# A change to a kernel

A Trainium2 kernel in raw Bass. Each change is traced through the code before it is run; then its result is given, and at the end why.

## The reference

~~~python
import numpy as np
import jax
import jax.numpy as jnp
def _softmax(x, axis=-1):
    return jax.nn.softmax(x, axis=axis)
def _gelu(x):
    return jax.nn.gelu(x, approximate=True)
def _silu(x):
    return jax.nn.silu(x)
def _sigmoid(x):
    return jax.nn.sigmoid(x)
def _layernorm(x, axis=-1, eps=1e-05):
    m = jnp.mean(x, axis=axis, keepdims=True)
    v = jnp.var(x, axis=axis, keepdims=True)
    return (x - m) / jnp.sqrt(v + eps)
def _scatter_add(tgt, idx, src, axis=0):
    return tgt.at[idx].add(src)
def _segment_sum(src, seg, n):
    return jax.ops.segment_sum(src, seg, n)
kernel_name = 'mk_adaln_ffn_d1_seqx_r2_3c370b'
def setup_inputs(seed: int=0):
    np.random.seed(seed)
    _w = jnp.asarray
    def _rec_inputs():
        import jax
        import jax.numpy as jnp
        _rk = jax.random.key(seed)
        x = -0.0003929 + 0.9999 * jax.random.normal(jax.random.fold_in(_rk, 1), (128, 128, 512), jnp.float32)
        _lenS = 128 - jax.random.randint(jax.random.fold_in(_rk, 7), (128,), 0, max(1, 128 // 4) + 1, jnp.int32)
        _lenS2 = 128 - jax.random.randint(jax.random.fold_in(_rk, 8), (128,), 0, max(1, 128 // 4) + 1, jnp.int32)
        itok_B_0_63 = jax.random.randint(jax.random.fold_in(_rk, 11), (128,), 0, 64, jnp.int32)
        return (x, itok_B_0_63)
    x, itok_B_0_63 = _rec_inputs()
    def _L0_cond_setup():
        import jax, jax.numpy as jnp
        import numpy as np
        NUM_CATEGORIES = 64
        INPUT_DIM = 512
        HIDDEN_DIM = 512
        B = 128
        S = 64
        key = jax.random.key(seed)
        kx, kc, kw = jax.random.split(key, 3)
        x = jax.random.normal(kx, (B, S, INPUT_DIM), dtype=jnp.float32)
        cat_ids = jax.random.randint(kc, (B,), 0, NUM_CATEGORIES, dtype=jnp.int32)
        W = 0.02 * jax.random.normal(kw, (NUM_CATEGORIES, INPUT_DIM, HIDDEN_DIM), dtype=jnp.float32)
        b = jnp.zeros((NUM_CATEGORIES, HIDDEN_DIM), dtype=jnp.float32)
        return {'x': x, 'cat_ids': cat_ids, 'W': W, 'b': b}
    _L0_cond_all = _L0_cond_setup()
    _L0_cond_in = {k: v for k, v in _L0_cond_all.items() if k in ('W', 'b')}
    del _L0_cond_all
    def _L0_ffn_setup():
        import jax, jax.numpy as jnp
        import numpy as np
        EPS = 1e-08
        key = jax.random.key(seed)
        kx, kw = jax.random.split(key)
        x = jax.random.normal(kx, (8, 2048, 512), dtype=jnp.float32)
        weight = jax.random.normal(kw, (512, 512), dtype=jnp.float32) * (1.0 / np.sqrt(512))
        return {'x': x, 'weight': weight}
    _L0_ffn_all = _L0_ffn_setup()
    _L0_ffn_in = {k: v for k, v in _L0_ffn_all.items() if k in ('weight',)}
    del _L0_ffn_all
    return {'x': x, 'itok_B_0_63': itok_B_0_63, 'L0_cond_W': _L0_cond_in['W'], 'L0_cond_b': _L0_cond_in['b'], 'L0_ffn_weight': _L0_ffn_in['weight']}
def reference(x, itok_B_0_63, L0_cond_W, L0_cond_b, L0_ffn_weight):
    import jax
    import jax.numpy as jnp
    def _L0_cond_ref(x, cat_ids, W, b):
        import jax, jax.numpy as jnp
        import numpy as np
        NUM_CATEGORIES = 64
        INPUT_DIM = 512
        HIDDEN_DIM = 512
        B = 128
        S = 64
        selected_W = W[cat_ids]
        selected_b = b[cat_ids]
        out = jnp.einsum('bsd,bdh->bsh', x, selected_W) + selected_b[:, None, :]
        return out
    def _L0_ffn_ref(x, weight):
        import jax, jax.numpy as jnp
        import numpy as np
        EPS = 1e-08
        w_scale = jnp.mean(jnp.abs(weight)) + EPS
        u = weight / w_scale
        w_quant = u + jax.lax.stop_gradient(jnp.clip(jnp.round(u), -1.0, 1.0) - u)
        a_scale = jnp.max(jnp.abs(x), axis=-1, keepdims=True) + EPS
        z = jnp.clip(x / a_scale * 127.0, -128.0, 127.0)
        a_quant = z + jax.lax.stop_gradient(jnp.round(z) - z)
        y = jnp.einsum('bsi,oi->bso', a_quant, w_quant)
        y = y * (w_scale * a_scale / 127.0)
        return y
    x = x + _L0_ffn_ref(_L0_cond_ref(x, itok_B_0_63, L0_cond_W, L0_cond_b), L0_ffn_weight)
    return x
_drawn_inputs = setup_inputs
def setup_inputs(seed=0):
    import zlib
    import numpy as np
    out = dict(_drawn_inputs(seed))
    spreads = {'L0_cond_b': (0.0, 0.1)}
    factors = {}
    for name, (base, spread) in spreads.items():
        noise = np.random.default_rng([zlib.crc32(name.encode()), seed]).standard_normal(out[name].shape)
        drawn = base * np.exp(spread * noise) if base else spread * noise
        out[name] = jnp.asarray(drawn.astype(out[name].dtype))
    for name, factor in factors.items():
        out[name] = (out[name] * factor).astype(out[name].dtype)
    return out
~~~

## The kernel

This version passes the check below. Parts that the changes do not touch are left out, as marked.

~~~python
import concourse.bass as bass
from concourse import mybir
from contextlib import ExitStack
F32 = mybir.dt.float32
F32R = mybir.dt.float32r
BF16 = mybir.dt.bfloat16
I32 = mybir.dt.int32
I8 = mybir.dt.int8
ALU = mybir.AluOpType
ACT = mybir.ActivationFunctionType
AX = mybir.AxisListType
P = 128
EPS = 1e-8
LEVELS = 127.0
NEW, W_OFFSET, RAW_OFFSET, CATEGORY, XT_ELEMENT, ROWS_ELEMENT, COLUMNS = 0, 1, 2, 3, 4, 5, 8
SEED_OFFSET, HI_NEW, HI_OFFSET, HI_RAW, HI_OUT, HI_COLUMNS = 0, 1, 2, 3, 4, 8
CAT_COLUMNS = 4
def adaln_ffn(nc, x, x_t, itok, cond_wb, ffn_t, out):
    B, S, D = x.shape
    C, _, W_ROW = cond_wb.shape
    O, KD = D, D // P
    KH = ffn_t.shape[1] // O
    H, W_FREE = KH * P, KD * KH * P
    assert B == P and S == P and W_ROW == W_FREE + H
    U = 8
    W_RING, XT_RING, Q_RING, STAT_RING = 4, 4, 4, 4
    COND_BANKS, PS_RING = 4, 2
    LO_AHEAD, HI_AHEAD, W_AHEAD, XT_AHEAD, ROWS_AHEAD = 3, 4, 6, 5, 1
    X_AHEAD, SEED_AHEAD, T_BEHIND, Y_BEHIND, STORE_BEHIND = 2, 3, 2, 3, 4
    PIECES = 2
    PIECE = W_FREE // PIECES
    BUSY, BUSY_BEHIND = 20, 4
    ctx = ExitStack()
    with ctx:
        def sb(name, shape, dt=F32):
            return ctx.enter_context(nc.sbuf_tensor("sb_" + name, shape, dt))
        def sem(name):
            return ctx.enter_context(nc.semaphore(name))
        w_raw = sb("w_raw", [P, W_RING * W_ROW])
        w_hi = sb("w_hi", [P, W_RING * W_FREE], F32R)
        w_lo = sb("w_lo", [P, W_RING * W_FREE], F32R)
        x_rows = sb("x_rows", [P, U, D])
        xT_raw = sb("xT_raw", [P, XT_RING, D])
        xT_hi = sb("xT_hi", [P, XT_RING, D], F32R)
        xT_lo = sb("xT_lo", [P, XT_RING, D], F32R)
        a_rounded = sb("a_rounded", [P, Q_RING, H], I8)
        aT = sb("aT", [P, Q_RING, H], BF16)
        absmax = sb("absmax", [P, STAT_RING])
        a_step = sb("a_step", [P, STAT_RING])
        a_inv = sb("a_inv", [P, STAT_RING])
        y_scale = sb("y_scale", [P, STAT_RING])
        ident = sb("ident", [P, P])
        ones = sb("ones", [P, P])
        zeros = sb("zeros", [P, H], BF16)
        free_index = sb("free_index", [P, P])
        part_index = sb("part_index", [P, 1])
        cat_row_i = sb("cat_row_i", [P, B], I32)
        cat_col_i = sb("cat_col_i", [P, 1], I32)
        cat_row = sb("cat_row", [P, B])
# ... lines 60 to 77 left out
        cat_col_bf = sb("cat_col_bf", [P, 1], BF16)
        part_index_bf = sb("part_index_bf", [P, 1], BF16)
        n_cats_below = sb("n_cats_below", [P, 1], I32)
        slots = sb("slots", [P, 1], I32)
        w_offset_col = sb("w_offset_col", [P, 1], BF16)
        raw_offset_col = sb("raw_offset_col", [P, 1], BF16)
        table = sb("table", [1, B + W_AHEAD, COLUMNS], I32)
        act_table = sb("act_table", [1, B + HI_AHEAD + STORE_BEHIND, HI_COLUMNS], I32)
        ffn_raw = sb("ffn_raw", [P, KH * O])
        ffn_abs = sb("ffn_abs", [P, KH * O], BF16)
        ffn_sum = sb("ffn_sum", [P, 1])
        w_scale = sb("w_scale", [P, 1])
        w_step = sb("w_step", [P, 1])
        half_up = sb("half_up", [P, 1])
        half_down = sb("half_down", [P, 1])
        ffn_minus = sb("ffn_minus", [P, KH * O], BF16)
        ffnT = sb("ffnT", [P, KH, O], BF16)
        marks = sb("marks", [P, 1])
        def ps(name, dt=F32, n=512):
            return ctx.enter_context(nc.psum_tensor("ps_" + name, [P, n], dt))
        cond_ps = [ps(f"cond{n}") for n in range(COND_BANKS)]
        y_ps = [ps(f"y{n}") for n in range(PS_RING)]
        aT_ps = [ps(f"aT{n}") for n in range(PS_RING)]
        last_halves = (y_ps[(B - 1) % PS_RING], cond_ps[0])
        cat_row_loaded = sem("cat_row_loaded")
        cat_col_loaded = sem("cat_col_loaded")
        ffn_loaded = sem("ffn_loaded")
        w0_loaded = [sem(f"w0_loaded{k}") for k in range(KD)]
        bias0_loaded = sem("bias0_loaded")
        xT_loaded = [sem(f"xT_loaded{n}") for n in range(XT_RING)]
        rows_loaded = [sem(f"rows_loaded{n}") for n in range(U)]
        w_loaded = [sem(f"w_loaded{n}") for n in range(U)]
        w_half_loaded = [sem(f"w_half_loaded{n}") for n in range(U)]
        stored = [sem(f"stored{n}") for n in range(U)]
        consts_done = sem("consts_done")
        start_dve = sem("start_dve")
        first_cat_loaded = sem("first_cat_loaded")
        first_there = sem("first_there")
        next_there = sem("next_there")
        firsts_there = sem("firsts_there")
# ... lines 118 to 143 left out
        cond_mm_done = sem("cond_mm_done")
        absmax_done = sem("absmax_done")
        a_step_done = sem("a_step_done")
        a_inv_done = sem("a_inv_done")
        y_scale_done = sem("y_scale_done")
        a_rounded_done = sem("a_rounded_done")
        aT_done = sem("aT_done")
        aT_moved = sem("aT_moved")
        y_mm_done = sem("y_mm_done")
        y_done = sem("y_done")
        block = ctx.enter_context(nc.Block())
        def row_of(eng, step, first, n):
            _, values = nc.values_load_multi_w_load_instructions(
                table[0:1, bass.ds(step, 1), first:first + n].rearrange("a s c -> a (s c)"),
                engines=[eng.engine], skip_runtime_bounds_check_because=
                "the table's entries are clamped or ranks among 128 when it is computed")
            return values
        def bounded(eng, value, most):
            return nc.s_assert_within(value, 0, most, skip_runtime_bounds_check_because=
                                      "the table's entries are clamped categories, ranks and slots")
        def w_slot(eng, step):
            new, offset = row_of(eng, step, NEW, 2)
            return bounded(eng, new, 1), bounded(eng, offset, (W_RING - 1) * W_FREE)
        def w_raw_slot(eng, step):
            new, offset, raw = row_of(eng, step, NEW, 3)
            return (bounded(eng, new, 1), bounded(eng, offset, (W_RING - 1) * W_FREE),
                    bounded(eng, raw, (W_RING - 1) * W_ROW))
        def over_steps(eng, body):
            for u in range(U):
                body(0, u, True, False)
            with eng.Fori(1, B // U - 1) as group:
                r0 = eng.snap(group * U)
                for u in range(U):
                    body(r0, u, False, False)
            for u in range(U):
                body(B - U, u, False, True)
        def xT_landed(step, n):
            return (step - n) * (16 // XT_RING) + 16
        def rows_landed(step, n):
            return (step - n) * (16 // U) + 16
        def w_landed(step, n):
            return (step - n) * (16 // U) + (0 if n == 0 else 16)
        @block.sync
        def _(sp):
            sp.dma_start(first_cat_i[:, :], itok[0:1].rearrange("(a b) -> a b", a=1)).then_inc(first_cat_loaded, 16)
            sp.dma_start(cat_row_i[:, :], itok.rearrange("(a b) -> a b", a=1).to_broadcast([P, B])).then_inc(cat_row_loaded, 16)
            sp.dma_start(xT_raw[:, 0, :], x_t[0, :, :]).then_inc(xT_loaded[0], 16)
            sp.dma_start(cat_col_i[:, :], itok.rearrange("(p a) -> p a", a=1)).then_inc(cat_col_loaded, 16)
            def load_xT(element, n):
                sp.dma_start(xT_raw[:, n, :],
                             x_t[bass.ds(element, 1), :, :].rearrange("a p f -> (a p) f")).then_inc(xT_loaded[n], 16)
            def load_rows(element, n):
                sp.dma_start(x_rows[:, n, :],
                             x[bass.ds(element, 1), :, :].rearrange("a s d -> (a s) d")).then_inc(rows_loaded[n], 16)
            def load_w(new, _, raw, category, n, freed):
                new = bounded(sp, new, 1)
                raw = bounded(sp, raw, (W_RING - 1) * W_ROW)
                category = bounded(sp, category, C - 1)
                with sp.If(new > 0):
                    if freed is not None:
                        sp.wait_ge(w_lo_done, freed * PIECES)
                        sp.sem_inc(raw_freed, 1)
                        sp.wait_ge(bias_seeded, freed)
                    sp.dma_start(w_raw[:, bass.ds(raw, PIECE)],
                                 cond_wb[bass.ds(category, 1), :, 0:PIECE].rearrange("c p f -> (c p) f"),
                                 ).then_inc(w_half_loaded[n], 16)
                    sp.dma_start(w_raw[:, bass.ds(raw + PIECE, W_ROW - PIECE)],
                                 cond_wb[bass.ds(category, 1), :, PIECE:W_ROW].rearrange("c p f -> (c p) f"),
                                 ).then_inc(w_loaded[n], 16)
                with sp.Else():
                    sp.sem_inc(w_half_loaded[n], 16)
                    sp.sem_inc(w_loaded[n], 16)
# ... lines 216 to 224 left out
                         cond_wb[bass.ds(category, 1), :, W_FREE:W_ROW].rearrange("c p f -> (c p) f")).then_inc(bias0_loaded, 16)
            sp.wait_ge(next_there, 1)
            _, (element,) = nc.values_load_multi_w_load_instructions(
                next_element[0:1, 0:1], engines=[sp.engine], skip_runtime_bounds_check_because="an element among 128")
            load_xT(bounded(sp, element, B - 1), 1)
            sp.dma_start(ffn_raw[:, :], ffn_t[:, :]).then_inc(ffn_loaded, 16)
            sp.dma_start(x_rows[:, 0, :], x[0, :, :]).then_inc(rows_loaded[0], 16)
            def xT_of(row):
                (element,) = row_of(sp, row, XT_ELEMENT, 1)
                return bounded(sp, element, B - 1)
            sp.wait_ge(elements_done, 3)
            for step in range(2, XT_RING):
                load_xT(xT_of(step + W_AHEAD - XT_AHEAD), step)
            sp.wait_ge(table_done, 1)
            for step in range(1, W_RING):
                load_w(*row_of(sp, step, NEW, 4), step, None)
            for step in range(W_RING, W_AHEAD):
# ... lines 242 to 248 left out
                if ahead >= XT_RING:
                    sp.wait_ge(x_lo_done, ahead - XT_RING + 1)
                    load_xT(bounded(sp, row[XT_ELEMENT], B - 1), ahead % XT_RING)
            def body(r0, u, first, last):
                r = r0 + u
                row = row_of(sp, r + W_AHEAD, NEW, ROWS_ELEMENT + 1)
                if not last or u + XT_AHEAD < U:
                    sp.wait_ge(x_lo_done, r + XT_AHEAD - XT_RING + 1)
                    load_xT(bounded(sp, row[XT_ELEMENT], B - 1), (u + XT_AHEAD) % XT_RING)
                if not last or u + ROWS_AHEAD < U:
                    n = (u + ROWS_AHEAD) % U
                    if not first or u + ROWS_AHEAD >= U:
                        sp.wait_ge(stored[n], rows_landed(r + ROWS_AHEAD - U, n))
                    load_rows(bounded(sp, row[ROWS_ELEMENT], B - 1), n)
                if not last or u + W_AHEAD < U:
                    load_w(*row[0:4], (u + W_AHEAD) % U, r + W_AHEAD - W_RING)
            over_steps(sp, body)
            elements = []
            for step in range(B - STORE_BEHIND, B):
                _, (element,) = nc.values_load_multi_w_load_instructions(
                    act_table[0:1, step + HI_AHEAD + STORE_BEHIND:step + HI_AHEAD + STORE_BEHIND + 1,
                              HI_OUT:HI_OUT + 1].rearrange("a s c -> a (s c)"),
                    engines=[sp.engine], skip_runtime_bounds_check_because="an element among 128")
                elements.append(bounded(sp, element, B - 1))
            for step in range(B - STORE_BEHIND, B):
                element = elements[step - B + STORE_BEHIND]
                for half in range(2 if step == B - 1 else 1):
                    first, end = (half * O // 2, (half + 1) * O // 2) if step == B - 1 else (0, O)
                    sp.wait_ge(y_done, step + 1 + half)
                    sp.dma_start(out[bass.ds(element, 1), :, first:end].rearrange("a s o -> (a s) o"),
                                 x_rows[:, step % U, first:end]).then_inc(stored[step % U], 16)
            for n in range(U):
                sp.wait_ge(stored[n], 16 * (B // U) + (16 if n == U - 1 else 0))
        @block.gpsimd
        def _(pool):
            pool.memset(zeros[:, :], 0.0).then_inc(consts_done, 1)
            pool.iota(free_index[:, :], [[1, P]], base=0, channel_multiplier=0,
                      allow_small_or_imprecise_dtypes=True).then_inc(consts_done, 1)
            pool.iota(part_index[:, :], [[1, 1]], base=0, channel_multiplier=1,
                      allow_small_or_imprecise_dtypes=True).then_inc(consts_done, 1)
            pool.memset(ident[:, :], 1.0).then_inc(consts_done, 1)
            pool.wait_ge(consts_done, 4)
            pool.affine_select(out=ident[:, :], in_=ident[:, :], compare_op=ALU.is_equal, fill=0.0,
                               base=0, pattern=[[-1, P]], channel_multiplier=1).then_inc(consts_done, 1)
            pool.memset(table[:, :, :], 0).then_inc(consts_done, 1)
            pool.memset(act_table[:, :, :], 0).then_inc(consts_done, 1)
            pool.memset(ones[:, :], 1.0).then_inc(consts_done, 1)
            def split_x_high(step, n):
                m = n % XT_RING
                pool.wait_ge(xT_loaded[m], xT_landed(step, m))
                pool.sem_inc(x_taken, 1)
                pool.tensor_copy(xT_hi[:, m, :], xT_raw[:, m, :]).then_inc(x_hi_done, 1)
            def split_x_low(step, n):
                m = n % XT_RING
                pool.wait_ge(x_hi_done, step + 1)
                pool.tensor_tensor(xT_lo[:, m, :], xT_raw[:, m, :], xT_hi[:, m, :].bitcast(F32),
                                   ALU.subtract).then_inc(x_lo_done, 1)
            split_x_high(0, 0)
            split_x_low(0, 0)
            for k in range(0, KD, 2):
                pool.wait_ge(w0_hi_done, k + 1)
                pool.tensor_tensor(w_lo[:, k * H:(k + 1) * H], w_raw[:, k * H:(k + 1) * H],
                                   w_hi[:, k * H:(k + 1) * H].bitcast(F32), ALU.subtract).then_inc(w0_lo_pool_done, 1)
# ... lines 312 to 315 left out
            def body(r0, u, first, last):
                r = r0 + u
                pool.wait_ge(cond_mm_done, r + 1)
                if not last or u + X_AHEAD < U:
                    split_x_low(r + X_AHEAD, (u + X_AHEAD) % U)
                s = u % STAT_RING
                if first and u == 0:
                    pool.wait_ge(ffn_scaled, 1)
                pool.wait_ge(absmax_done, r + 1)
                pool.sem_inc(absmax_taken, 1)
                pool.tensor_scalar(y_scale[:, s:s + 1], absmax[:, s:s + 1], EPS, w_step[:, 0:1],
                                   ALU.add, ALU.mult).then_inc(y_scale_done, 1)
                if not last or u + X_AHEAD + 1 < U:
                    split_x_high(r + X_AHEAD + 1, (u + X_AHEAD + 1) % U)
            over_steps(pool, body)
        @block.scalar
        def _(act):
            def act_row(step):
                _, (seeded, new, offset, raw, element) = nc.values_load_multi_w_load_instructions(
                    act_table[0:1, bass.ds(step, 1), 0:HI_OUT + 1].rearrange("a s c -> a (s c)"),
                    engines=[act.engine], skip_runtime_bounds_check_because=
                    "the table's entries are flags, places in rings, and elements among 128, when it is computed")
                return (bounded(act, seeded, (W_RING - 1) * W_ROW), bounded(act, new, 1),
                        bounded(act, offset, (W_RING - 1) * W_FREE), bounded(act, raw, (W_RING - 1) * W_ROW),
                        bounded(act, element, B - 1))
            def seed(raw, n):
                act.activation(cond_ps[n % COND_BANKS][:, :], w_raw[:, bass.ds(raw + W_FREE, H)],
                               ACT.Copy).then_inc(bias_seeded, 1)
            def split_high(new, offset, raw, step, n):
                with act.If(new > 0):
                    for piece in range(PIECES):
                        act.wait_ge((w_half_loaded[n], w_loaded[n])[piece], w_landed(step, n))
                        at = offset + piece * PIECE
                        act.activation(w_hi[:, bass.ds(at, PIECE)], w_raw[:, bass.ds(raw + piece * PIECE, PIECE)],
                                       ACT.Copy).then_inc(w_hi_done, 1)
                with act.Else():
                    if type(step) is not int or step > 1:
                        act.wait_ge(w_hi_done, (step - 1) * PIECES)
                    act.sem_inc(w_hi_done, PIECES)
            act.wait_ge(consts_done, 1)
            act.activation(marks[:, 0:1], zeros[:, 0:1], ACT.Abs)
            def w0_high(k):
                act.wait_ge(w0_loaded[k], 16)
                act.activation(w_hi[:, k * H:(k + 1) * H], w_raw[:, k * H:(k + 1) * H],
                               ACT.Copy).then_inc(w0_hi_done, 1)
            for k in range(KD):
                w0_high(k)
            act.wait_ge(consts_done, 7)
            act.wait_ge(elements_mm_done, 1)
            for column, behind in ((XT_ELEMENT, W_AHEAD - XT_AHEAD), (ROWS_ELEMENT, W_AHEAD - ROWS_AHEAD)):
                act.activation(table[:, behind:behind + B, column], y_ps[1][0:1, 0:B],
                               ACT.Copy).then_inc(elements_done, 1)
            act.activation(act_table[:, HI_AHEAD + STORE_BEHIND:HI_AHEAD + STORE_BEHIND + B, HI_OUT], y_ps[1][0:1, 0:B],
                           ACT.Copy).then_inc(elements_done, 1)
            act.wait_ge(table_done, 1)
            for step in range(1, SEED_AHEAD):
# ... lines 372 to 374 left out
                if step == 1:
                    act.wait_ge(banks_opened, COND_BANKS - 2)
                    act.wait_ge(bias0_loaded, 16)
                seed(seeded, step)
# ... lines 379 to 381 left out
            act.activation(act_table[:, HI_AHEAD - SEED_AHEAD:HI_AHEAD - SEED_AHEAD + B, SEED_OFFSET], table[:, 0:B, RAW_OFFSET],
                           ACT.Copy).then_inc(act_table_done, 1)
            act.activation(act_table[:, 0:B, HI_NEW:HI_RAW + 1], table[:, 0:B, NEW:RAW_OFFSET + 1],
                           ACT.Copy).then_inc(act_table_done, 1)
            act.wait_ge(act_table_done, 2)
            for step in range(1, HI_AHEAD):
                _, new, offset, raw, _ = act_row(step)
                split_high(new, offset, raw, step, step)
            def store(element, step, n):
                act.wait_ge(y_done, step + 1)
                act.dma_start(out[bass.ds(element, 1), :, :].rearrange("a s o -> (a s) o"),
                              x_rows[:, n, :]).then_inc(stored[n], 16)
            def move(step, n, first):
                act.wait_ge(aT_done, step + 1)
                if not first or n >= Q_RING:
                    act.wait_ge(y_mm_done, step - Q_RING + 1)
                packed = aT_ps[n % PS_RING][:, 0:P].bitcast(I8)
                act.activation(aT[:, n % Q_RING, :].rearrange("p (k s) -> p k s", k=KH),
                               packed.rearrange("p (s k) -> p k s", k=KH), ACT.Copy).then_inc(aT_moved, 1)
            def body(r0, u, first, last):
                r = r0 + u
                seeded, new, offset, raw, element = act_row(r + HI_AHEAD)
                if not last or u + SEED_AHEAD < U:
                    n = (u + SEED_AHEAD) % U
                    act.wait_ge(w_loaded[n], w_landed(r + SEED_AHEAD, n))
                    if first and u + SEED_AHEAD == COND_BANKS - 1:
                        act.wait_ge(banks_opened, COND_BANKS - 1)
                    if not first or u + SEED_AHEAD >= COND_BANKS:
                        act.wait_ge(a_rounded_done, r + SEED_AHEAD - COND_BANKS + 1)
                    seed(seeded, n)
                if not first or u >= T_BEHIND:
                    move(r - T_BEHIND, (u - T_BEHIND) % U, first)
                if not first or u >= Q_RING:
                    act.wait_ge(aT_done, r - Q_RING + 1)
                act.wait_ge(a_inv_done, r + 1)
                act.activation(a_rounded[:, u % Q_RING, :], cond_ps[u % COND_BANKS][:, :], ACT.Copy,
                               scale=a_inv[:, u % STAT_RING:u % STAT_RING + 1]).then_inc(a_rounded_done, 1)
                if not first or u >= STORE_BEHIND:
                    store(element, r - STORE_BEHIND, (u - STORE_BEHIND) % U)
                if last and u == U - 1:
                    for n in range(U - T_BEHIND, U):
                        move(B - U + n, n, False)
                if not last or u + HI_AHEAD < U:
                    split_high(new, offset, raw, r + HI_AHEAD, (u + HI_AHEAD) % U)
            over_steps(act, body)
        @block.vector
        def _(dve):
            begun = [0]
            def begin(instruction):
                begun[0] += 1
                instruction.then_inc(start_dve, 1)
            def done():
                dve.wait_ge(start_dve, begun[0])
# ... lines 435 to 437 left out
            begin(dve.tensor_scalar(cat_row[:, :], cat_row_i[:, :], 0.0, float(C - 1), ALU.max, ALU.min))
            dve.wait_ge(consts_done, 5)
            done()
            begin(dve.scalar_tensor_tensor(key_base[:, :], cat_row[:, :], float(B), free_index[:, :], ALU.mult, ALU.add))
# ... lines 442 to 463 left out
            def w0_low(k):
                dve.wait_ge(w0_hi_done, k + 1)
                dve.tensor_tensor(w_lo[:, k * H:(k + 1) * H], w_raw[:, k * H:(k + 1) * H],
                                  w_hi[:, k * H:(k + 1) * H].bitcast(F32), ALU.subtract).then_inc(w0_lo_done, 1)
# ... lines 468 to 477 left out
            dve.wait_ge(table_mm_done, 1)
            dve.wait_ge(consts_done, 6)
            dve.tensor_copy(table[:, 0:B, 0:CAT_COLUMNS],
                            cond_ps[COND_BANKS - 1][0:1, :].rearrange("a (b c) -> a b c", c=CAT_COLUMNS)).then_inc(table_done, 1)
            w0_low(3)
            def split_low(new, offset, raw, step):
                with dve.If(new > 0):
                    for piece in range(PIECES):
                        at = offset + piece * PIECE
                        dve.wait_ge(w_hi_done, (step - 1) * PIECES + piece + 1)
                        dve.tensor_tensor(w_lo[:, bass.ds(at, PIECE)], w_raw[:, bass.ds(raw + piece * PIECE, PIECE)],
                                          w_hi[:, bass.ds(at, PIECE)].bitcast(F32), ALU.subtract).then_inc(w_lo_done, 1)
                with dve.Else():
                    if type(step) is not int or step > 1:
                        dve.wait_ge(w_lo_done, (step - 1) * PIECES)
                    dve.sem_inc(w_lo_done, PIECES)
            dve.wait_ge(table_done, 1)
            split_low(*w_raw_slot(dve, 1), 1)
            def ternary_begin():
                dve.wait_ge(ffn_sum_mm_done, 1)
                begin(dve.tensor_scalar(w_scale[:, :], y_ps[0][:, 8:9], 1.0 / (O * H), EPS, ALU.mult, ALU.add))
                done()
                begin(dve.tensor_scalar(half_up[:, :], w_scale[:, :], 0.5, None, ALU.mult))
                begin(dve.tensor_scalar(half_down[:, :], w_scale[:, :], -0.5, None, ALU.mult))
                dve.tensor_scalar(w_step[:, :], w_scale[:, :], 1.0 / LEVELS, None, ALU.mult).then_inc(ffn_scaled, 1)
                done()
                dve.tensor_scalar(ffn_minus[:, :], ffn_raw[:, :], half_down[:, 0:1], None,
                                  ALU.is_lt).then_inc(ffn_minus_done, 1)
            def ternary_end():
                dve.wait_ge(ffn_minus_done, 1)
                dve.scalar_tensor_tensor(ffnT[:, :, :].rearrange("p k o -> p (k o)"), ffn_raw[:, :], half_up[:, 0:1],
                                         ffn_minus[:, :], ALU.is_gt, ALU.subtract).then_inc(ffn_ternary, 1)
            def result(step, n):
                s = n % STAT_RING
                dve.wait_ge(y_mm_done, step + 1)
                dve.wait_ge(y_scale_done, step + 1)
                dve.wait_ge(rows_loaded[n], rows_landed(step, n))
                dve.scalar_tensor_tensor(x_rows[:, n, :], y_ps[n % PS_RING][:, :], y_scale[:, s:s + 1],
                                         x_rows[:, n, :], ALU.mult, ALU.add).then_inc(y_done, 1)
            def body(r0, u, first, last):
                r = r0 + u
                s = u % STAT_RING
                if not last and not (first and u == 0) or last and u + LO_AHEAD < U:
                    new, offset, raw = w_raw_slot(dve, r + LO_AHEAD)
                dve.wait_ge(cond_mm_done, r + 1)
                if first and u == 0:
                    dve.wait_ge(bias0_loaded, 16)
                    dve.tensor_tensor(cond_ps[0][:, :], cond_ps[0][:, :], w_raw[:, W_FREE:W_ROW], ALU.add).then_inc(bias0_added, 1)
                    dve.wait_ge(bias0_added, 1)
                dve.tensor_reduce(absmax[:, s:s + 1], cond_ps[u % COND_BANKS][:, :], AX.X, ALU.max,
                                  apply_absolute_value=True).then_inc(absmax_done, 1)
                dve.wait_ge(absmax_done, r + 1)
                dve.tensor_scalar(a_step[:, s:s + 1], absmax[:, s:s + 1], EPS, 1.0 / LEVELS,
                                  ALU.add, ALU.mult).then_inc(a_step_done, 1)
                dve.wait_ge(a_step_done, r + 1)
                dve.reciprocal(a_inv[:, s:s + 1], a_step[:, s:s + 1]).then_inc(a_inv_done, 1)
                if first and u == 0:
                    for step in range(2, LO_AHEAD):
                        split_low(*w_raw_slot(dve, step), step)
                    ternary_begin()
                    new, offset, raw = w_raw_slot(dve, LO_AHEAD)
                elif first and u == 1:
                    ternary_end()
                elif not first or u >= Y_BEHIND:
                    result(r - Y_BEHIND, (u - Y_BEHIND) % U)
                if not last or u + LO_AHEAD < U:
                    split_low(new, offset, raw, r + LO_AHEAD)
            over_steps(dve, body)
            for u in range(U - Y_BEHIND, U - 1):
                result(B - U + u, u)
            dve.wait_ge(y_scale_done, B)
            dve.wait_ge(rows_loaded[U - 1], rows_landed(B - 1, U - 1))
            s = (B - 1) % STAT_RING
            for half in range(2):
                dve.wait_ge(y_mm_done, B + half)
                dve.scalar_tensor_tensor(x_rows[:, U - 1, half * O // 2:(half + 1) * O // 2], last_halves[half][:, 0:O // 2],
                                         y_scale[:, s:s + 1], x_rows[:, U - 1, half * O // 2:(half + 1) * O // 2],
                                         ALU.mult, ALU.add).then_inc(y_done, 1)
        @block.tensor
        def _(pe):
            def open_bank(n):
                pe.matmul(cond_ps[n][:, :], zeros[:, 0:P], zeros[:, :], start=True, stop=True,
                          skip_group_check=True).then_inc(banks_opened, 1)
            pe.wait_ge(consts_done, 1)
            for n in range(1, COND_BANKS - 1):
                open_bank(n)
            for _ in range(BUSY):
                pe.matmul(cond_ps[0][:, :], zeros[:, 0:P], zeros[:, :], start=True, stop=True)
            pe.wait_ge(placed, 1)
            pe.matmul(y_ps[1][0:1, 0:B], part_index_bf[:, 0:1], place[:, :], start=True, stop=True).then_inc(elements_mm_done, 1)
            table_ps = cond_ps[COND_BANKS - 1][0:1, :].rearrange("a (b c) -> a b c", c=CAT_COLUMNS)
            pe.wait_ge(firsts_there, 1)
            pe.matmul(y_ps[0][:, 0:1], later_cat[:, :], is_first[:, :], start=True, stop=True).then_inc(counts_mm_done, 1)
            pe.matmul(table_ps[:, :, NEW], is_first[:, 0:1], place[:, :], start=True, stop=False, skip_group_check=True)
            pe.matmul(table_ps[:, :, CATEGORY], cat_col_bf[:, 0:1], place[:, :], start=False, stop=False, skip_group_check=True)
            def rest_of_table():
                pe.wait_ge(offsets_there, 1)
                pe.matmul(table_ps[:, :, W_OFFSET], w_offset_col[:, 0:1], place[:, :], start=False, stop=False, skip_group_check=True)
                pe.matmul(table_ps[:, :, RAW_OFFSET], raw_offset_col[:, 0:1], place[:, :], start=False, stop=True,
                          skip_group_check=True).then_inc(table_mm_done, 1)
            for _ in range(BUSY_BEHIND):
                pe.matmul(cond_ps[0][:, :], zeros[:, 0:P], zeros[:, :], start=True, stop=True)
            rest_of_table()
            def second_product(step, n, first):
                pe.wait_ge(aT_moved, step + 1)
                if first and n == 0:
                    pe.wait_ge(ffn_ternary, 1)
                if not first or n >= PS_RING:
                    pe.wait_ge(y_done, step - PS_RING + 1)
                for k in range(KH):
                    last_mm = pe.matmul(y_ps[n % PS_RING][:, :], aT[:, n % Q_RING, k * P:(k + 1) * P],
                                        ffnT[:, k, :], start=(k == 0), stop=(k == KH - 1))
                last_mm.then_inc(y_mm_done, 1)
            def a_transpose(step, n, first):
                pe.wait_ge(a_rounded_done, step + 1)
                if first and n == 0:
                    pe.wait_ge(consts_done, 5)
                if not first or n >= PS_RING:
                    pe.wait_ge(aT_moved, step - PS_RING + 1)
                pe.transpose(aT_ps[n % PS_RING][:, 0:P], a_rounded[:, n % Q_RING, :].bitcast(F32),
                             ident[:, :]).then_inc(aT_done, 1)
            def body(r0, u, first, last):
                r = r0 + u
                start = first and u == 0
                if start:
                    offset = 0
                else:
                    _, offset = w_slot(pe, r)
                pe.wait_ge(x_lo_done, r + 1)
                if not start:
                    pe.wait_ge(bias_seeded, r)
                n = u % XT_RING
                for k in range(KD):
                    if start:
                        pe.wait_ge((w0_lo_pool_done, w0_lo_done)[k % 2], k // 2 + 1)
                    elif k * PIECES % KD == 0:
                        pe.wait_ge(w_lo_done, (r - 1) * PIECES + k * PIECES // KD + 1)
                    x_hi_k = xT_hi[:, n, k * P:(k + 1) * P]
                    x_lo_k = xT_lo[:, n, k * P:(k + 1) * P]
                    w_hi_k = w_hi[:, bass.ds(offset + k * H, H)]
                    w_lo_k = w_lo[:, bass.ds(offset + k * H, H)]
                    ps_cond = cond_ps[u % COND_BANKS][:, :]
                    pe.matmul(ps_cond, x_hi_k, w_hi_k, start=(start and k == 0), stop=False, skip_group_check=True)
                    pe.matmul(ps_cond, x_hi_k, w_lo_k, start=False, stop=False, skip_group_check=True)
                    last_mm = pe.matmul(ps_cond, x_lo_k, w_hi_k, start=False, stop=(k == KD - 1), skip_group_check=True)
                last_mm.then_inc(cond_mm_done, 1)
                if start:
                    pe.wait_ge(table_done, 1)
                    open_bank(COND_BANKS - 1)
                if first and u == 1:
                    pe.wait_ge(ffn_summed, 1)
                    pe.wait_ge(consts_done, 8)
                    pe.matmul(y_ps[0][:, 8:9], ones[:, :], ffn_sum[:, :], start=True, stop=True).then_inc(ffn_sum_mm_done, 1)
                if not first or u >= T_BEHIND:
                    a_transpose(r - T_BEHIND, (u - T_BEHIND) % U, first)
                if not first or u >= Y_BEHIND:
                    second_product(r - Y_BEHIND, (u - Y_BEHIND) % U, first)
                if last and u == U - 1:
                    a_transpose(r - 1, u - 1, False)
                    second_product(r - 2, u - 2, False)
                    a_transpose(r, u, False)
                    second_product(r - 1, u - 1, False)
                    pe.wait_ge(aT_moved, r + 1)
                    pe.wait_ge(y_done, r - PS_RING + 1)
                    for half in range(2):
                        for k in range(KH):
                            last_mm = pe.matmul(last_halves[half][:, 0:O // 2], aT[:, u % Q_RING, k * P:(k + 1) * P],
                                                ffnT[:, k, half * O // 2:(half + 1) * O // 2], start=(k == 0), stop=(k == KH - 1))
                        last_mm.then_inc(y_mm_done, 1)
            over_steps(pe, body)
def kernel(x, itok_B_0_63, L0_cond_W, L0_cond_b, L0_ffn_weight):
# ... lines 649 to 652 left out
    x, w, ffn = np.asarray(x), np.asarray(L0_cond_W), np.asarray(L0_ffn_weight)
    B, S, D = x.shape
    C, _, H = w.shape
    O = ffn.shape[0]
    x_t = x.reshape(B, S, D // P, P).transpose(0, 3, 2, 1).reshape(B, P, D // P * S)
    w_rows = w.reshape(C, D // P, P, H).transpose(0, 2, 1, 3).reshape(C, P, D // P * H)
    b_rows = np.broadcast_to(np.asarray(L0_cond_b)[:, None, :], (C, P, H))
    wb_rows = np.concatenate([w_rows, b_rows], axis=2)
    ffn_rows = ffn.T.reshape(P, H // P * O)
    arrays, args = {}, []
    given = {"x": x, "x_t": x_t, "itok": itok_B_0_63, "cond_wb": wb_rows, "ffn_t": ffn_rows}
    for name, a in given.items():
        a = np.ascontiguousarray(a)
        arrays[name] = a
        args.append(nc.dram_tensor(name, a.shape, mybir.dt.from_np(a.dtype), kind="ExternalInput").ap())
    out = nc.dram_tensor("out", x.shape, mybir.dt.float32, kind="ExternalOutput").ap()
# ... lines 669 to 671 left out
~~~

## The check

Each version is built for the chip and then run in the instruction-level simulator with its race detector on. The run must end, and the outputs must be finite and agree with the reference within bounds. A version can fail by a data race, a semaphore race, a deadlock, NaN or inf, wrong values, a read of memory that it has not written, or a refusal by the build. The simulator fills memory that was never written with NaN and refuses most reads of bytes that still belong to an earlier tile.

## Change 1, to the kernel above

~~~diff
--- before.py
+++ after.py
@@ -24,9 +24,9 @@
     assert B == P and S == P and W_ROW == W_FREE + H
     U = 8
     W_RING, XT_RING, Q_RING, STAT_RING = 4, 4, 4, 4
-    COND_BANKS, PS_RING = 4, 2
-    LO_AHEAD, HI_AHEAD, W_AHEAD, XT_AHEAD, ROWS_AHEAD = 3, 4, 6, 5, 1
-    X_AHEAD, SEED_AHEAD, T_BEHIND, Y_BEHIND, STORE_BEHIND = 2, 3, 2, 3, 4
+    COND_BANKS, PS_RING = 4, 4
+    LO_AHEAD, HI_AHEAD, W_AHEAD, XT_AHEAD = 3, 4, 6, 5
+    X_AHEAD, SEED_AHEAD, T_BEHIND, MOVE_BEHIND, Y_BEHIND, STORE_BEHIND, ROWS_BEHIND = 2, 3, 1, 4, 5, 6, 2
     PIECES = 2
     PIECE = W_FREE // PIECES
     BUSY, BUSY_BEHIND = 20, 4
@@ -44,11 +44,12 @@
         xT_hi = sb("xT_hi", [P, XT_RING, D], F32R)
         xT_lo = sb("xT_lo", [P, XT_RING, D], F32R)
         a_rounded = sb("a_rounded", [P, Q_RING, H], I8)
+        a_pairs = sb("a_pairs", [P, Q_RING, H], I8)
         aT = sb("aT", [P, Q_RING, H], BF16)
         absmax = sb("absmax", [P, STAT_RING])
         a_step = sb("a_step", [P, STAT_RING])
         a_inv = sb("a_inv", [P, STAT_RING])
-        y_scale = sb("y_scale", [P, STAT_RING])
+        y_scale = sb("y_scale", [P, U])
         ident = sb("ident", [P, P])
         ones = sb("ones", [P, P])
         zeros = sb("zeros", [P, H], BF16)
@@ -81,7 +82,7 @@
         slots = sb("slots", [P, 1], I32)
         w_offset_col = sb("w_offset_col", [P, 1], BF16)
         raw_offset_col = sb("raw_offset_col", [P, 1], BF16)
-        table = sb("table", [1, B + W_AHEAD, COLUMNS], I32)
+        table = sb("table", [1, B + W_AHEAD + ROWS_BEHIND, COLUMNS], I32)
         act_table = sb("act_table", [1, B + HI_AHEAD + STORE_BEHIND, HI_COLUMNS], I32)
         ffn_raw = sb("ffn_raw", [P, KH * O])
         ffn_abs = sb("ffn_abs", [P, KH * O], BF16)
@@ -97,7 +98,6 @@
             return ctx.enter_context(nc.psum_tensor("ps_" + name, [P, n], dt))
         cond_ps = [ps(f"cond{n}") for n in range(COND_BANKS)]
         y_ps = [ps(f"y{n}") for n in range(PS_RING)]
-        aT_ps = [ps(f"aT{n}") for n in range(PS_RING)]
         last_halves = (y_ps[(B - 1) % PS_RING], cond_ps[0])
         cat_row_loaded = sem("cat_row_loaded")
         cat_col_loaded = sem("cat_col_loaded")
@@ -108,6 +108,7 @@
         rows_loaded = [sem(f"rows_loaded{n}") for n in range(U)]
         w_loaded = [sem(f"w_loaded{n}") for n in range(U)]
         w_half_loaded = [sem(f"w_half_loaded{n}") for n in range(U)]
+        pairs_landed = [sem(f"pairs_landed{n}") for n in range(Q_RING)]
         stored = [sem(f"stored{n}") for n in range(U)]
         consts_done = sem("consts_done")
         start_dve = sem("start_dve")
@@ -147,7 +148,6 @@
         a_inv_done = sem("a_inv_done")
         y_scale_done = sem("y_scale_done")
         a_rounded_done = sem("a_rounded_done")
-        aT_done = sem("aT_done")
         aT_moved = sem("aT_moved")
         y_mm_done = sem("y_mm_done")
         y_done = sem("y_done")
@@ -181,6 +181,8 @@
             return (step - n) * (16 // XT_RING) + 16
         def rows_landed(step, n):
             return (step - n) * (16 // U) + 16
+        def pairs_there(step, n):
+            return (step - n) * (16 // Q_RING) + 16
         def w_landed(step, n):
             return (step - n) * (16 // U) + (0 if n == 0 else 16)
         @block.sync
@@ -228,7 +230,11 @@
                 next_element[0:1, 0:1], engines=[sp.engine], skip_runtime_bounds_check_because="an element among 128")
             load_xT(bounded(sp, element, B - 1), 1)
             sp.dma_start(ffn_raw[:, :], ffn_t[:, :]).then_inc(ffn_loaded, 16)
-            sp.dma_start(x_rows[:, 0, :], x[0, :, :]).then_inc(rows_loaded[0], 16)
+            def transpose_pairs(step, n):
+                q = n % Q_RING
+                sp.wait_ge(a_rounded_done, step + 1)
+                sp.dma_start_transpose(a_pairs[:, q, :].bitcast(BF16).rearrange("p (b s) -> p b s", s=S),
+                                       a_rounded[:, q, :].bitcast(BF16)).then_inc(pairs_landed[q], 16)
             def xT_of(row):
                 (element,) = row_of(sp, row, XT_ELEMENT, 1)
                 return bounded(sp, element, B - 1)
@@ -252,17 +258,28 @@
             def body(r0, u, first, last):
                 r = r0 + u
                 row = row_of(sp, r + W_AHEAD, NEW, ROWS_ELEMENT + 1)
+                if not first or u >= T_BEHIND:
+                    if not first or u - T_BEHIND >= Q_RING:
+                        sp.wait_ge(aT_moved, r - T_BEHIND - Q_RING + 1)
+                    transpose_pairs(r - T_BEHIND, (u - T_BEHIND) % U)
                 if not last or u + XT_AHEAD < U:
                     sp.wait_ge(x_lo_done, r + XT_AHEAD - XT_RING + 1)
                     load_xT(bounded(sp, row[XT_ELEMENT], B - 1), (u + XT_AHEAD) % XT_RING)
-                if not last or u + ROWS_AHEAD < U:
-                    n = (u + ROWS_AHEAD) % U
-                    if not first or u + ROWS_AHEAD >= U:
-                        sp.wait_ge(stored[n], rows_landed(r + ROWS_AHEAD - U, n))
+                if not first or u >= ROWS_BEHIND:
+                    n = (u - ROWS_BEHIND) % U
+                    if not first:
+                        sp.wait_ge(stored[n], rows_landed(r - ROWS_BEHIND - U, n))
                     load_rows(bounded(sp, row[ROWS_ELEMENT], B - 1), n)
                 if not last or u + W_AHEAD < U:
                     load_w(*row[0:4], (u + W_AHEAD) % U, r + W_AHEAD - W_RING)
             over_steps(sp, body)
+            for step in range(B - ROWS_BEHIND, B):
+                (element,) = row_of(sp, step + W_AHEAD + ROWS_BEHIND, ROWS_ELEMENT, 1)
+                sp.wait_ge(stored[step % U], rows_landed(step - U, step % U))
+                load_rows(bounded(sp, element, B - 1), step % U)
+            for step in range(B - T_BEHIND, B):
+                sp.wait_ge(aT_moved, step - Q_RING + 1)
+                transpose_pairs(step, step % U)
             elements = []
             for step in range(B - STORE_BEHIND, B):
                 _, (element,) = nc.values_load_multi_w_load_instructions(
@@ -323,7 +340,7 @@
                     pool.wait_ge(ffn_scaled, 1)
                 pool.wait_ge(absmax_done, r + 1)
                 pool.sem_inc(absmax_taken, 1)
-                pool.tensor_scalar(y_scale[:, s:s + 1], absmax[:, s:s + 1], EPS, w_step[:, 0:1],
+                pool.tensor_scalar(y_scale[:, u:u + 1], absmax[:, s:s + 1], EPS, w_step[:, 0:1],
                                    ALU.add, ALU.mult).then_inc(y_scale_done, 1)
                 if not last or u + X_AHEAD + 1 < U:
                     split_x_high(r + X_AHEAD + 1, (u + X_AHEAD + 1) % U)
@@ -362,7 +379,7 @@
                 w0_high(k)
             act.wait_ge(consts_done, 7)
             act.wait_ge(elements_mm_done, 1)
-            for column, behind in ((XT_ELEMENT, W_AHEAD - XT_AHEAD), (ROWS_ELEMENT, W_AHEAD - ROWS_AHEAD)):
+            for column, behind in ((XT_ELEMENT, W_AHEAD - XT_AHEAD), (ROWS_ELEMENT, W_AHEAD + ROWS_BEHIND)):
                 act.activation(table[:, behind:behind + B, column], y_ps[1][0:1, 0:B],
                                ACT.Copy).then_inc(elements_done, 1)
             act.activation(act_table[:, HI_AHEAD + STORE_BEHIND:HI_AHEAD + STORE_BEHIND + B, HI_OUT], y_ps[1][0:1, 0:B],
@@ -392,12 +409,12 @@
                 act.dma_start(out[bass.ds(element, 1), :, :].rearrange("a s o -> (a s) o"),
                               x_rows[:, n, :]).then_inc(stored[n], 16)
             def move(step, n, first):
-                act.wait_ge(aT_done, step + 1)
+                act.wait_ge(pairs_landed[n % Q_RING], pairs_there(step, n % Q_RING))
                 if not first or n >= Q_RING:
                     act.wait_ge(y_mm_done, step - Q_RING + 1)
-                packed = aT_ps[n % PS_RING][:, 0:P].bitcast(I8)
-                act.activation(aT[:, n % Q_RING, :].rearrange("p (k s) -> p k s", k=KH),
-                               packed.rearrange("p (s k) -> p k s", k=KH), ACT.Copy).then_inc(aT_moved, 1)
+                act.activation(aT[:, n % Q_RING, :].rearrange("p (b t s) -> p b t s", t=2, s=S),
+                               a_pairs[:, n % Q_RING, :].rearrange("p (b s t) -> p b t s", t=2, s=S),
+                               ACT.Copy).then_inc(aT_moved, 1)
             def body(r0, u, first, last):
                 r = r0 + u
                 seeded, new, offset, raw, element = act_row(r + HI_AHEAD)
@@ -409,17 +426,15 @@
                     if not first or u + SEED_AHEAD >= COND_BANKS:
                         act.wait_ge(a_rounded_done, r + SEED_AHEAD - COND_BANKS + 1)
                     seed(seeded, n)
-                if not first or u >= T_BEHIND:
-                    move(r - T_BEHIND, (u - T_BEHIND) % U, first)
-                if not first or u >= Q_RING:
-                    act.wait_ge(aT_done, r - Q_RING + 1)
+                if not first or u >= MOVE_BEHIND:
+                    move(r - MOVE_BEHIND, (u - MOVE_BEHIND) % U, first)
                 act.wait_ge(a_inv_done, r + 1)
                 act.activation(a_rounded[:, u % Q_RING, :], cond_ps[u % COND_BANKS][:, :], ACT.Copy,
                                scale=a_inv[:, u % STAT_RING:u % STAT_RING + 1]).then_inc(a_rounded_done, 1)
                 if not first or u >= STORE_BEHIND:
                     store(element, r - STORE_BEHIND, (u - STORE_BEHIND) % U)
                 if last and u == U - 1:
-                    for n in range(U - T_BEHIND, U):
+                    for n in range(U - MOVE_BEHIND, U):
                         move(B - U + n, n, False)
                 if not last or u + HI_AHEAD < U:
                     split_high(new, offset, raw, r + HI_AHEAD, (u + HI_AHEAD) % U)
@@ -508,11 +523,10 @@
                 dve.scalar_tensor_tensor(ffnT[:, :, :].rearrange("p k o -> p (k o)"), ffn_raw[:, :], half_up[:, 0:1],
                                          ffn_minus[:, :], ALU.is_gt, ALU.subtract).then_inc(ffn_ternary, 1)
             def result(step, n):
-                s = n % STAT_RING
                 dve.wait_ge(y_mm_done, step + 1)
                 dve.wait_ge(y_scale_done, step + 1)
                 dve.wait_ge(rows_loaded[n], rows_landed(step, n))
-                dve.scalar_tensor_tensor(x_rows[:, n, :], y_ps[n % PS_RING][:, :], y_scale[:, s:s + 1],
+                dve.scalar_tensor_tensor(x_rows[:, n, :], y_ps[n % PS_RING][:, :], y_scale[:, n:n + 1],
                                          x_rows[:, n, :], ALU.mult, ALU.add).then_inc(y_done, 1)
             def body(r0, u, first, last):
                 r = r0 + u
@@ -547,7 +561,7 @@
                 result(B - U + u, u)
             dve.wait_ge(y_scale_done, B)
             dve.wait_ge(rows_loaded[U - 1], rows_landed(B - 1, U - 1))
-            s = (B - 1) % STAT_RING
+            s = U - 1
             for half in range(2):
                 dve.wait_ge(y_mm_done, B + half)
                 dve.scalar_tensor_tensor(x_rows[:, U - 1, half * O // 2:(half + 1) * O // 2], last_halves[half][:, 0:O // 2],
@@ -588,14 +602,6 @@
                     last_mm = pe.matmul(y_ps[n % PS_RING][:, :], aT[:, n % Q_RING, k * P:(k + 1) * P],
                                         ffnT[:, k, :], start=(k == 0), stop=(k == KH - 1))
                 last_mm.then_inc(y_mm_done, 1)
-            def a_transpose(step, n, first):
-                pe.wait_ge(a_rounded_done, step + 1)
-                if first and n == 0:
-                    pe.wait_ge(consts_done, 5)
-                if not first or n >= PS_RING:
-                    pe.wait_ge(aT_moved, step - PS_RING + 1)
-                pe.transpose(aT_ps[n % PS_RING][:, 0:P], a_rounded[:, n % Q_RING, :].bitcast(F32),
-                             ident[:, :]).then_inc(aT_done, 1)
             def body(r0, u, first, last):
                 r = r0 + u
                 start = first and u == 0
@@ -628,15 +634,11 @@
                     pe.wait_ge(ffn_summed, 1)
                     pe.wait_ge(consts_done, 8)
                     pe.matmul(y_ps[0][:, 8:9], ones[:, :], ffn_sum[:, :], start=True, stop=True).then_inc(ffn_sum_mm_done, 1)
-                if not first or u >= T_BEHIND:
-                    a_transpose(r - T_BEHIND, (u - T_BEHIND) % U, first)
                 if not first or u >= Y_BEHIND:
                     second_product(r - Y_BEHIND, (u - Y_BEHIND) % U, first)
                 if last and u == U - 1:
-                    a_transpose(r - 1, u - 1, False)
-                    second_product(r - 2, u - 2, False)
-                    a_transpose(r, u, False)
-                    second_product(r - 1, u - 1, False)
+                    for behind in range(Y_BEHIND - 1, 0, -1):
+                        second_product(r - behind, u - behind, False)
                     pe.wait_ge(aT_moved, r + 1)
                     pe.wait_ge(y_done, r - PS_RING + 1)
                     for half in range(2):
@@ -658,7 +660,7 @@
     w_rows = w.reshape(C, D // P, P, H).transpose(0, 2, 1, 3).reshape(C, P, D // P * H)
     b_rows = np.broadcast_to(np.asarray(L0_cond_b)[:, None, :], (C, P, H))
     wb_rows = np.concatenate([w_rows, b_rows], axis=2)
-    ffn_rows = ffn.T.reshape(P, H // P * O)
+    ffn_rows = ffn.T.reshape(H // (2 * P), P, 2, O).transpose(1, 0, 2, 3).reshape(P, H // P * O)
     arrays, args = {}, []
     given = {"x": x, "x_t": x_t, "itok": itok_B_0_63, "cond_wb": wb_rows, "ffn_t": ffn_rows}
     for name, a in given.items():
~~~

### Trace

1. The diff in order.
- Constants: PS_RING 2→4; ROWS_AHEAD replaced by ROWS_BEHIND=2; T_BEHIND=1, MOVE_BEHIND=4, Y_BEHIND=5, STORE_BEHIND=6.
- SBUF: new `a_pairs` [128,4,512] I8; `y_scale` widened to U=8 columns; `table` grows to 128+6+2=136 rows; `act_table` to 128+4+6=138.
- PSUM: `aT_ps` removed, `y_ps` has 4 banks.
- Semaphores: `pairs_landed[4]` added, `aT_done` removed; `pairs_there` added.
- sync: row 0 preload removed, `transpose_pairs` added, rows loaded 2 behind, two tail loops.
- gpsimd: `y_scale` column u.
- scalar: ROWS_ELEMENT shift 8, `move` reads `a_pairs`, the `aT_done` wait before rounding removed.
- vector: `y_scale` column n. tensor: `a_transpose` removed, tail loop. Host: `ffn_rows` reordered.

2. PSUM: 4 cond + 4 y = 8 banks of 2 KiB, exactly 8. `last_halves` = (y_ps[127%4=3], cond_ps[0]). SBUF growth is 2 KiB for `a_pairs`, 16 bytes for `y_scale`, 64 bytes for `table` and 64 for `act_table`. The large rings are w_raw 4*2560*4=40960, w_hi and w_lo 32768 each, x_rows 16384, three xT rings 24576, ffn_raw 8192, ffn_abs/ffn_minus/ffnT 12288, aT 4096, a_rounded 2048; together about 174 KB plus small items, well under 208 KiB.

3. Transpose legality. Source `a_rounded[:, q, :].bitcast(BF16)` is [128,256] of 2 bytes; destination is [128, 2, 128] BF16 in SBUF. It is issued from SP, which is HWDGE; 2-byte dtype, partitions a multiple of 16, slot start q*512 bytes, a multiple of 32 if the tensor base is. The Trainium skill's DMA page permits exactly this form: HWDGE, SBUF destination, 2-byte. Only SP transposes, so a single stream exists and no remote writes occur. The 3-D destination form depends on the builder; its bytes are two blocks b with partition p holding pair b*128+p for each s.

4. Values. Pair j = h//2, with h=2j+t. After the transpose, partition p, block b, row s holds bytes t of h=2(128b+p)+t. `move` reads "p (b s t)" and writes "p (b t s)", so chunk k=2b+t of aT holds h=256b+2p+t. Host: ffn.T is [H,O], reshaped (2,128,2,O) with h=256b+2p+t, transposed to (p,b,t,o). Chunk k=2b+t matches. The `rearrange` with t=2,s=128 gives b=2 on both sides. Fit. Could int8 bit patterns be changed by a BF16 transfer? The DMA copies 2-byte elements and no cast occurs. Could they look like NaN to a checker? Pairs such as 0x7F80 upward need a high byte 127 or -1 with the low byte's top bit: routine in int8 data. The old path carried int8 quads as F32 through the PE, which met such patterns too; a DMA moves bytes. That closes the numerical side.

5. `pairs_landed` counts: slot q, steps q,q+4,...; pairs_there(step,q)=(step-q)*4+16: step 0→16, step 4→32. Correct. May two DMAs share the semaphore in flight? Transpose step 4 in slot 0 is issued after `aT_moved >= 4-4+1=1`, and move 0 waited for 16. So the increments are ordered. At body r, the SP wait is aT_moved >= r-1-4+1=r-4; slot of step r-1 was previously used by r-5, needing aT_moved>=r-4. Exact. First group: condition u-1>=4, u=5: wait 1. Right.

6. a_rounded reuse. ACT writes step r in slot r%4, previously read by transpose r-4. ACT body r first does move(r-4), waiting `pairs_landed` for step r-4, so the transpose has landed. Full 16 includes read completion. The move precedes the rounding on the same queue. Closed even with `aT_done` removed.

7. aT reuse: move step waits y_mm_done >= step-3, i.e. matmul step-4 done. move(r-4) in ACT body r requires second_product(r-8). The first wait is at step 4: wait 1. In the second group `first` is False. In the tail `False`. PE second_product(step) waits aT_moved>=step+1. The ACT Copy of I8 a_pairs into BF16 is SBUF to SBUF, exact for |v|<=127.

8. y_ps reuse: second_product waits y_done>=step-3 → result step-4 done. First: step 0 to 2 fall in u=5..7 with n<4, `first` true; no wait. Bank 0 holds earlier values: counts (column 0) and ffn_sum at column 8, read by DVE in ternary_begin. Second_product(0) waits ffn_ternary, which follows. y_ps[1] held elements for the ACT activations (elements_done) and possibly hidden DVE reads; product 1 follows product 0's aT_moved wait, so ACT's reads preceded. y_ps[2] and y_ps[3] have no printed earlier use. Step 3 is in group two: `not first`, wait y_done >= 3-3=0, trivial.

9. DVE body r: result(r-5) for u>=5, else branches: u==0, u==1, then `elif not first or u>=5`. Result(r-5) waits y_mm_done>=r-4; PE body r issues second_product(r-5) after cond matmul r. Tail: range(3,7) → results 123..126, then halves for 127. Body covers up to 127-5=122. Good. PE tail: behind 4,3,2,1 → 123..126, with n=u-behind=3..6. Then y_done >= 127-4+1=124: result 123 done, bank 3 free. cond_ps[0] reuse: last user step 124; a_rounded read 124 by ACT and absmax by DVE. PE waits aT_moved>=128, which implies rounding 124 and earlier; absmax 124 precedes a_inv 124. Half counts y_mm_done 128, 129. Good.

10. y_scale: Pool writes column u at step r; old content step r-8 is read by result(r-8) on DVE. Pool waits absmax_done>=r+1; DVE's body r-3 issued result(r-8), three bodies earlier. Does absmax_done(r) order its completion? DVE is in-order, and result(r-8) issued before absmax r; is there a wait? y_done of r-8 was awaited by PE second_product(r-4) — issued in body r+1, so not. Yet split_low and many waits intervene. SP/ACT: the store of r-8 in ACT body r-2 waits y_done>=r-7, before rounding r-2; seed for r (a_rounded_done>=r-3) does not include it by itself, but seeding step r+1 happens in body r-2 before the store. ACT body r-1 seeds r+2. Does anything reach absmax r? cond_mm r waits bias_seeded r, seeded in body r-3. Through w_hi_done: split_high in ACT body r-2 covers r+2. Not before cond_mm r. Question: is DVE in-order completion accepted? absmax_done>=r+1 is an increment by a later DVE instruction whose completion follows on a strict FIFO queue. Old code: column s at r, old r-4 read by result(r-4) in body r-1, with the same reasoning at distance one body and still less intervening. The new distance is larger, and `dve.wait_ge(absmax_done, r+1)` self-waits in bodies r-3..r sit after the read. Closed by DVE order.

11. Row loads. SP body r loads rows for step r-2 into slot (u-2)%8, reading column ROWS_ELEMENT of table row r+6. The table places step at behind=8: row (step+8)=r+6. Right. Tail: step+W_AHEAD+ROWS_BEHIND=134,135 in 136 rows. `row_of` with a Python int through `bass.ds(step,1)` is used elsewhere. The column write [8,136) fits. Memset of table covers 136 rows. Copy by DVE writes columns 0:4; disjoint from ROWS_ELEMENT 5. act_table HI_OUT written from 10 to 138; read act_row(r+4), for the store of r-6: row (r-6)+10=r+4. Tail reads step+10 ≤137. Good.

12. stored waits. rows_landed(r-2-8, n)= (step-8-n)*2+16. Second group, r=8,u=0: step 6, n=6; rows_landed(-2,6)= (-8)*2+16=0: trivially passes, correct as slot 6 is fresh. r=10: step 8, n=0: rows_landed(0,0)=16, store 0. ACT stores 0 in body 6. Good. Tail steps 126,127: rows_landed(118,6)=112*2+16=240, 15 stores: steps 6..118, yes. First group: steps 0..5 no wait.

13. Final stores. ACT stores up to 127-6=121; SP tail stores range(122,128). Elements list is 6 entries, index step-122. Mixed queues share stored[n]: slot 2 store 122 by SP, slot 2's 114 by ACT; load_rows 122 waited for store 114. Final counts 256, plus 16 for n=7. Good. Register pressure: SP holds 6 elements against 4 before; each also could lower to a register. The count of registers is not printed, and elements were snapped in the same manner; other row values are dead there.

14. Deadlock tests. SP body r waits a_rounded_done>=r (T_BEHIND=1), then x_lo_done>=r+2, then loads rows r-2, and W for r+6. ACT rounding r-1 needs cond_mm r-1. w for r+5 was issued in body r-1. ACT body r-1 needs w_loaded r+2 and, after rounding, split_high r+3. Fine. aT_moved>=r-4 on SP: move(r-5) occurs in ACT body r-1 before rounding r-1; satisfied. ACT move(r-4) in body r needs transpose r-4, in SP body r-3, which needs a_rounded r-4. ACT move(r-4) also needs y_mm_done>=r-7: second_product(r-8) in PE body r-3, needing aT_moved r-7 (ACT body r-4). ACT store(r-6) needs result(r-6), DVE body r-1, needing rows r-6 (SP body r-4) and second_product(r-6), PE body r-1, needing aT_moved≥r-5 i.e. move(r-6) in ACT body r-2. SP rows r-2 waits store(r-10), ACT body r-4. Acyclic. `load_w` freed = r+2: waits w_lo_done>=(r+2)*2, i.e. split low of step r+2, done by DVE body r-1, and bias_seeded≥r+2, i.e. step r+2 in ACT body r-1. DVE body r-1 needs result(r-6), with rows r-6 already loaded.

15. Tail: SP loads rows 126,127 waiting stores 118,119: ACT bodies 124,125. Then transpose 127 waits aT_moved>=124 — move 123, ACT body 127 — then a_rounded_done>=128. In ACT, after rounding 127 and store 121, moves 124..127: move 127 waits pairs of 127, from SP tail. Move 127 needs y_mm_done>=124: second_product(123), PE tail, needing aT_moved≥124 and y_done≥120. DVE body 127 result(122) then tails. Closed.

16. Semaphore order at x_rows: `load_rows` on slot n versus DVE result, rows_landed(step,n) unchanged; with preload of row 0 removed, slot 0's count starts at step 0's load, at r=2. 16. Good. Removed a_transpose waits: `consts_done 5` for ident and cond bank 3 effects; on pe ident only fed the transpose. pe waits a_rounded before reusing cond banks: bank of step r needs rounding r-4, carried by bias_seeded on ACT, which waits a_rounded_done; cond bank absmax read precedes a_inv. For step 0 bank: bias_seeded 4. Closed.

17. SP early rows: the table's ROWS_ELEMENT wait is `elements_done >= 3` earlier; ACT writes it in its preamble. A rounded-slot write by ACT before the read by SP's DMA is ordered by `a_rounded_done`. The a_pairs overwrite is ordered by aT_moved.

18. DMA slices: w_loaded etc. unchanged. Semaphore total rises by 3; the total before is not fully printed (partly left out: kernel).

19. Forecast. The riskiest access is the transposing DMA into `a_pairs`, whose ordering is closed by `pairs_landed` and `aT_moved`, and whose layout matches `ffn_rows`; residual doubt lies in the builder's acceptance of the 3-D destination. No fault was found, so a pass is expected.

Verdict before the run: it passes the check (chance of passing: 77 in 100).

### Result

The version produced NaN or inf.

~~~text
NonfiniteError: sb_a_rounded has 183 nan elements, 0.5584716796875%
~~~

## Trying a fix

The message reports 183 NaN elements in `sb_a_rounded`, 0.558 percent. 183 is that share of 32768 = 128 * 256, the size of `a_rounded[:, q, :].bitcast(BF16)`, the source of the new `dma_start_transpose`. It holds pairs of int8 bytes. A pair reads as a bf16 NaN when its high byte is 127 or -1 and its low byte is negative but not -128. A value of -1 is common, so such pairs are routine. The change's BF16 view therefore meets the check for nonfinite numbers, although the bytes are sound. Trace step 4 dismissed these patterns. A repair has to keep the 2-byte element and the layout but give the transfer an integer type. `a_pairs` gets the same bytes under the same view, so both views change together and no cast arises.

~~~diff
--- before.py
+++ after.py
@@ -234,6 +234,6 @@
                 q = n % Q_RING
                 sp.wait_ge(a_rounded_done, step + 1)
-                sp.dma_start_transpose(a_pairs[:, q, :].bitcast(BF16).rearrange("p (b s) -> p b s", s=S),
-                                       a_rounded[:, q, :].bitcast(BF16)).then_inc(pairs_landed[q], 16)
+                sp.dma_start_transpose(a_pairs[:, q, :].bitcast(mybir.dt.uint16).rearrange("p (b s) -> p b s", s=S),
+                                       a_rounded[:, q, :].bitcast(mybir.dt.uint16)).then_inc(pairs_landed[q], 16)
             def xT_of(row):
                 (element,) = row_of(sp, row, XT_ELEMENT, 1)
~~~

An unsigned 16-bit element has no NaN pattern, and both sides keep the same type, shape, strides and bytes, so `move` reads the same int8 pairs and the semaphores are untouched. The main risk is that the build refuses an integer transpose, since the Trainium skill's DMA page names bf16 and fp16 as the 2-byte types. A later fault hidden by this early stop, in values or ordering, is the smaller risk; the recount of both found none. Chance of passing: 77 in 100.

The patched version passed the check.

The run confirms that the build accepts `mybir.dt.uint16` on both sides of the transpose and that the values agree with the reference. It was not run on a chip. The patch only quiets the check: the bytes moved, their layout and the order of events are those of the failing version. It gives up no overlap and no part of the change. `a_pairs` was mended together with the source, though no run tested either view alone.

## Why change 1 failed

The rule comes from the message and the run: the check refuses an operand of the transposing DMA that is not finite under its float dtype. Before the change `a_rounded` went through `pe.transpose` under an F32 view, which passed.

On a chip harm is unlikely: source and destination share one dtype, so no cast occurs. The Trainium skill's DMA page gives "(bf16, fp16)" as the 2-byte dtypes.

The trace in hindsight. Step 4 went wrong. It named the pattern as "routine in int8 data", then closed with "a DMA moves bytes. That closes the numerical side." That answers for the chip, while the question it had asked was what a checker would see. The check lists "NaN or inf" as a failure separate from "wrong values", and the bf16 view of `a_rounded` was printed.

The step also leaned on the old path. `pe.transpose` with `a_rounded` under a `bitcast(F32)` could meet such patterns and passed, but nothing printed says why it was not refused, so it could not vouch for a DMA operand with a different dtype and instruction. Step 19 then placed the residual doubt in the 3-D destination, and the patched version passes with that form.

Step 10 has two slips that did not decide the result. In ACT body r-2 the store of r-8, with its wait on `y_done`, comes after rounding r-2 and not before it. In DVE body r-3 the wait on `absmax_done` comes before `result(r-8)`, so only the waits of bodies r-2 to r sit after that read.

To carry over. When packed integer bytes are bitcast to a float dtype only to be moved, work out which byte pairs form an all-ones exponent and ask whether the check tests that operand for finiteness, separately from whether the bytes survive.
